# A change to a kernel

A Trainium2 kernel in raw Bass. Each change is traced through the code before it is run; then its result is given, and at the end why.

## The inputs

From the reference program:

~~~python
kernel_name = 'mk_decoder_postln_d1_seqx_r8_986c12'
~~~

The reference program's inputs, by name, type and shape:

~~~text
x: float32 [8, 128, 512]
ctx_4096: float32 [8, 128, 512]
mask_BxSxS2_ff0: float32 [8, 128, 128]
L0_attn_w_qkv: float32 [1536, 512]
L0_attn_b_qkv: float32 [1536]
L0_attn_w_out: float32 [512, 512]
L0_attn_b_out: float32 [512]
L0_xattn_wq: float32 [512, 4096]
L0_xattn_wk: float32 [512, 1024]
L0_xattn_wv: float32 [512, 1024]
L0_xattn_wo: float32 [4096, 512]
L0_ffn_gate_w: float32 [512, 8]
L0_ffn_up_w: float32 [512, 1024]
L0_ffn_down_w: float32 [1024, 512]
L0_ffn_fc1_w: float32 [512, 256]
L0_ffn_fc2_w: float32 [256, 512]
L0_ffn_expert_w: float32 [256, 256]
L0_ffn_ln_gamma: float32 [512]
L0_ffn_ln_beta: float32 [512]
~~~

## The kernel

This version passes the check below. Parts that the changes do not touch are left out, as marked.

~~~python
from contextlib import ExitStack
import concourse.bass as bass
from concourse import mybir
F32 = mybir.dt.float32
F32R = mybir.dt.float32r
ALU = mybir.AluOpType
ACT = mybir.ActivationFunctionType
AX = mybir.AxisListType
P = 128
B = 8
S = 128
D = 512
C = D // P
NT = B * S
HALF = NT // 2
HS = 32
DH = D // HS
HG = 4
NG = 8
# ... lines 20 to 26 left out
def layer_norm(eng, z, out, stats, moments, rstd, sems, count):
    s_stats, s_moments, s_var, s_rstd = sems
    eng.bn_stats(stats, z).then_inc(s_stats, 1)
    eng.wait_ge(s_stats, count)
    eng.bn_aggr(moments, stats).then_inc(s_moments, 1)
    eng.wait_ge(s_moments, count)
    eng.tensor_scalar(moments[:, 1:2], moments[:, 1:2], EPS, None, ALU.add).then_inc(s_var, 1)
    eng.wait_ge(s_rstd, count)
    return eng.tensor_scalar(out, z, moments[:, 0:1], rstd, ALU.subtract, ALU.mult)
def inverse_root(eng, moments, rstd, power, sems, count):
    eng.wait_ge(sems[2], count)
    eng.tensor_tensor(rstd, moments[:, 1:2], power, ALU.pow).then_inc(sems[3], 1)
class Turn:
    def __init__(self, nc, ctx, name, x_nat, ident, power):
        sb = lambda s, shape: ctx.enter_context(nc.sbuf_tensor(f"{name}_norm_{s}", shape, F32))
        sem = lambda s: ctx.enter_context(nc.semaphore(f"{name}_norm_{s}"))
        self.x, self.ident, self.power = x_nat, ident, power
        self.xT = self.banks = None
        self.stats, self.moments, self.rstd = sb("stats", [P, B, 6]), sb("moments", [P, B, 2]), sb("rstd", [P, B])
        self.s_stats, self.s_moments, self.s_var, self.s_rstd = sem("stats"), sem("moments"), sem("var"), sem("rstd")
# ... lines 47 to 66 stand in the diff
        n = len(self.banks)
        if b >= n:
            eng.wait_ge(self.s_lo, b - n + 1)
        for c in range(C):
            mm = eng.transpose(self.banks[b % n][:, c * S:(c + 1) * S], self.x[:, b, c * P:(c + 1) * P], self.ident)
        mm.then_inc(self.s_tp, 1)
    def _tile(self, b, part):
        bank = self.banks[b % len(self.banks)][:, :].rearrange("p (c s) -> p c s", c=C)
        return bank, self.xT[part][:, :, b * S:(b + 1) * S]
    def hi(self, eng, b):
        eng.wait_ge(self.s_tp, b + 1)
        bank, out = self._tile(b, 0)
        eng.activation(out, bank, ACT.Copy).then_inc(self.s_hi, 1)
    def lo(self, eng, b):
# ... lines 81 to 86 stand in the diff
    BASE = {"exp": 0, "fc2": 1, "fc1": 3}
    def __init__(self, nc, ctx, stage, w, cT, sources):
        sem = lambda s: ctx.enter_context(nc.semaphore(f"next_{s}"))
        self.stage, self.w, self.sources = stage, w, sources
        self.up = [t.rearrange("p c (h n) -> p (c h) n", h=2) for t in cT]
        self.s_piece = [sem(f"piece{i}") for i in range(self.RING)]
        self.s_hi, self.s_lo = sem("hi"), [sem("lo_pool"), sem("lo_vector")]
    def place(self, kind, j, lo):
        return self.up[lo][:, j, :] if kind == "up" else self.w[lo][:, self.BASE[kind] + j, :]
    def on_vector(self, n):
        return n % 3 == 2
    def wait_split(self, eng, count):
        for i in range(2):
            wait(eng, self.s_lo[i], sum(self.on_vector(n) == bool(i) for n in range(count)))
    def load(self, eng, n):
        kind, j = self.PIECES[n]
        self.wait_split(eng, n - self.RING + 1)
        eng.dma_start(self.stage[:, n % self.RING, :], self.sources[kind][:, j, :]).then_inc(self.s_piece[n % self.RING], 16)
    def hi(self, eng, n):
        eng.wait_ge(self.s_piece[n % self.RING], 16 * (n // self.RING + 1))
        eng.activation(self.place(*self.PIECES[n], 0), self.stage[:, n % self.RING, :], ACT.Copy).then_inc(self.s_hi, 1)
    def lo(self, eng, n):
        eng.wait_ge(self.s_hi, n + 1)
        eng.tensor_tensor(self.place(*self.PIECES[n], 1), self.stage[:, n % self.RING, :],
                          self.place(*self.PIECES[n], 0).bitcast(F32), ALU.subtract)\
           .then_inc(self.s_lo[self.on_vector(n)], 1)
def wait(eng, sem, value):
    if not isinstance(value, int) or value > 0:
        eng.wait_ge(sem, value)
def load_heads(eng, b, pair, q, k, qs, kd, s_load):
    cs, tok = slice(4 * pair, 4 * pair + 4), bass.ts(b, S)
    eng.dma_start(qs[:, cs, :].bitcast(F32), q[:, cs, tok].bitcast(F32)).then_inc(s_load[pair], 16)
# ... lines 119 to 125 stand in the diff
    pieces = [(kind, c, 0) for c in range(C) for kind in ("x", "w")] + \
             [("w", c, 1) for c in range(C)] + [("x", c, 1) for c in range(C)] + \
             [("w", c, 2) for c in range(C)]
    at = {p: n for n, p in enumerate(pieces)}
    tiles = [("qk", m, h) for h, part in ((0, 0), (0, 1), (1, 0), (1, 1)) for m in range(part * C, part * C + C)] + \
            [("v", b, 0) for b in range(B)]
    order = tiles
    Q_DONE = 3 * C
    BANKS = 4
# ... lines 135 to 141 stand in the diff
        bv = sb("bv", [P, D])
        val = sb("val", [P, 2, D])
        acc = [ctx.enter_context(nc.psum_tensor(f"A_acc{i}", [P, D], F32)) for i in range(BANKS)]
        s_piece = [sem(f"piece{i}") for i in range(RING)]
        s_alibi, s_x, s_xb, s_zero = sem("alibi"), sem("x"), sem("xb"), sem("zero")
        s_bias, s_hi, s_lo, s_acc = sem("bias"), sem("hi"), sem("lo"), sem("acc")
        s_val, s_vhi, s_vlo = sem("val"), sem("vhi"), sem("vlo")
        block = ctx.enter_context(nc.Block())
        def weights(part, c, lo):
            return kd[:, (0 if part == 1 else C) + c, 4 * lo:4 * lo + 4, :].rearrange("p r s -> p (r s)")
        def place(piece, lo):
            kind, c, n = piece
            return weights(n, c, lo) if kind == "w" else xT[lo][:, c, n * D:(n + 1) * D]
        AHEAD = 12
        def pieces_with(i):
            return [AHEAD + i] if i < C else [AHEAD + C + i - Q_DONE - 1] if 0 <= i - Q_DONE - 1 < C else []
        @block.sync
        def _(eng):
            for n, piece in enumerate(pieces):
# ... lines 161 to 167 stand in the diff
                    eng.dma_start(bv[:, :], bv_d).then_inc(s_bias, 16)
                if n == AHEAD:
# ... lines 170 to 189 stand in the diff
                src = val[:, i % 2, :]
                if kind == "qk":
                    dst = (q if m < C else k)[:, 2 * (m % C), h * HALF:(h + 1) * HALF]
                else:
                    dst = vhl[:, m, :, 0:DH]
                    src = src.rearrange("p (h d) -> p h d", d=DH)
                eng.activation(dst, src, ACT.Copy).then_inc(s_vhi, 1)
# ... lines 197 to 203 left out
        def _(eng):
            def chunk(i, c):
                kind, m, h = order[i]
                if kind == "qk":
                    eng.wait_ge(s_lo, max(at["w", c, m // C], at["x", c, h]) + 1)
                    st = [weights(m // C, c, j)[:, m % C * P:(m % C + 1) * P] for j in range(2)]
                    mv = [t[:, c, h * HALF:(h + 1) * HALF] for t in xT]
                else:
                    eng.wait_ge(s_lo, at["w", c, 2] + 1)
# ... lines 213 to 222 left out
                for c in range(C):
                    chunk(i, c)
        @block.vector
# ... lines 226 to 232 stand in the diff
                eng.wait_ge(s_acc, i + 1)
                if i >= 2:
                    eng.wait_ge(s_vlo, i - 1)
# ... lines 236 to 238 left out
                if kind == "v":
                    eng.tensor_tensor(out, acc[i % BANKS][:, :], bv[:, :], ALU.add).then_inc(s_val, 1)
                elif m < C:
                    eng.tensor_scalar(out, acc[i % BANKS][:, :], bqk[:, m:m + 1], DH ** -0.5,
                                      ALU.add, ALU.mult).then_inc(s_val, 1)
                else:
                    eng.tensor_scalar(out, acc[i % BANKS][:, :], bqk[:, m:m + 1], None,
                                      ALU.add).then_inc(s_val, 1)
            for n in range(AHEAD):
                piece_lo(n)
            for i in range(len(order)):
# ... lines 250 to 252 left out
                if i == 4 * C:
                    eng.memset(kd[:, 0:C, :, :].bitcast(F32), 0.0).then_inc(s_zero, 1)
        @block.gpsimd
        def _(eng):
            for i, (kind, m, h) in enumerate(order):
                eng.wait_ge(s_vhi, i + 1)
                src = val[:, i % 2, :]
                if kind == "qk":
                    t = q if m < C else k
                    hi, lo = (t[:, 2 * (m % C) + j, h * HALF:(h + 1) * HALF] for j in range(2))
                else:
                    src = src.rearrange("p (h d) -> p h d", d=DH)
                    hi, lo = vhl[:, m, :, 0:DH], vhl[:, m, :, DH:2 * DH]
                eng.tensor_tensor(lo, src, hi.bitcast(F32), ALU.subtract).then_inc(s_vlo, 1)
                if i % 2 == 1 and i // 2 in range(2, 2 + B):
# ... lines 268 to 274 stand in the diff
    LOADS = 16 * (8 + 1)
    with ExitStack() as ctx:
        sb = lambda name, shape, dt=F32: ctx.enter_context(nc.sbuf_tensor("B_" + name, shape, dt))
        pb = lambda name: ctx.enter_context(nc.psum_tensor("B_" + name, [P, D], F32))
        sem = lambda name: ctx.enter_context(nc.semaphore("B_" + name))
        wout = [sb("wout" + s, [P, C, D], F32R) for s in ("h", "l")]
        prob = sb("prob", [P, 4, HG * S])
        pT = [sb("pT" + s, [P, 2, HG * S], F32R) for s in ("h", "l")]
        top = sb("top", [P, 2, HG])
# ... lines 284 to 295 left out
        s_zero, s_wst, s_whi, s_wlo = sem("zero"), sem("wst"), sem("whi"), sem("wlo")
        s_sc, s_top, s_ntop, s_exp = sem("sc"), sem("top"), sem("ntop"), sem("exp")
        s_tp, s_phi, s_plo, s_pv = sem("tp"), sem("phi"), sem("plo"), sem("pv")
        s_rden, s_ohl, s_oadd, s_o = sem("rden"), sem("ohl"), sem("oadd"), sem("o")
        s_ot, s_ohi, s_olo, s_y, s_z = sem("ot"), sem("ohi"), sem("olo"), sem("y"), sem("z")
        block = ctx.enter_context(nc.Block())
        SPLIT = [(0, 4), (0, 7), (1, 1), (1, 3)]
        def live(b, G, lag=0):
# ... lines 304 to 316 left out
        def _(eng):
            def load(b, pair):
                eng.wait_ge(s_sc, NG * (b - 1) + PAIR * (pair + 1))
                load_heads(eng, b, pair, q, k, qs, kd, s_load)
            eng.wait_ge(s_zero, 1)
            load_heads(eng, 0, 1, q, k, qs, kd, s_load)
            for pair in range(2):
                load(1, pair)
# ... lines 325 to 330 stand in the diff
            for c in range(C):
# ... lines 332 to 338 stand in the diff
                n = NG * b + G
                if G in (0, 4) and follows(b):
                    eng.wait_ge(s_pv, n - LV)
                    wait(eng, s_oadd, 2 * b - 2 + G // 4)
                    eng.activation(ohl[:, :, :],
                                   ov[G // 4][:, :].rearrange("p (h t d) -> p h t d", t=2, d=DH)[:, :, 1, :],
                                   ACT.Copy).then_inc(s_ohl, 1)
                if G == 6 and follows(b):
                    eng.wait_ge(s_ot, b)
                    wait(eng, s_y, b - 1)
                    eng.activation(oT[0][:, :, :], ot[:, :].rearrange("p (c s) -> p c s", c=C),
                                   ACT.Copy).then_inc(s_ohi, 1)
                if live(b, G, LT):
                    eng.wait_ge(s_tp, n - LT + 1)
                    wait(eng, s_pv, n - LT - 1)
                    eng.activation(pT[0][:, G % 2, :], tp[G % 2][:, :], ACT.Copy).then_inc(s_phi, 1)
# ... lines 355 to 369 left out
        def _(eng):
            def step(b, G):
# ... lines 372 to 412 left out
                if G == 7 and follows(b):
# ... lines 414 to 416 left out
                    eng.wait_ge(s_wlo, C)
# ... lines 418 to 423 left out
        def _(eng):
            def step(b, G):
                n = NG * b + G
                if live(b, G):
                    eng.wait_ge(s_sc, n + 1)
                    wait(eng, s_tp, n - 3)
                    eng.memset(carrier[:, :], 0.0)
# ... lines 431 to 437 stand in the diff
                    eng.tensor_scalar(ntop[:, G % 4, :], top[:, G % 2, :], -1.0, None, ALU.mult).then_inc(s_ntop, 1)
                if G in (0, 4) and live(b, G, 1):
                    half = 1 - G // 4
                    eng.wait_ge(s_exp, n)
                    eng.reciprocal(rden[:, 16 * half:16 * half + 16],
                                   total[:, 16 * half:16 * half + 16]).then_inc(s_rden, 1)
                if G in (0, 4) and follows(b):
                    half, done = G // 4, 2 * b - 1 + G // 4
# ... lines 446 to 448 left out
                    eng.tensor_tensor(o[:, heads, :],
                                      ov[half][:, :].rearrange("p (h t d) -> p h t d", t=2, d=DH)[:, :, 0, :],
                                      ohl[:, :, :], ALU.add).then_inc(s_oadd, 1)
# ... lines 452 to 465 left out
                if isinstance(b, int) and (b, G) in SPLIT:
                    c = SPLIT.index((b, G))
                    eng.wait_ge(s_whi, c + 1)
                    eng.tensor_tensor(wout[1][:, c, :], wst[:, :], wout[0][:, c, :].bitcast(F32),
                                      ALU.subtract).then_inc(s_wlo, 1)
                if G == 7 and follows(b):
# ... lines 472 to 486 stand in the diff
    with ExitStack() as ctx:
        sb = lambda name, shape, dt=F32: ctx.enter_context(nc.sbuf_tensor("C_" + name, shape, dt))
        pb = lambda name: ctx.enter_context(nc.psum_tensor("C_" + name, [P, D], F32))
        sem = lambda name: ctx.enter_context(nc.semaphore("C_" + name))
        pair = lambda name, shape: [sb(name + s, shape, F32R) for s in ("h", "l")]
        q = pair("q", [P, Q, NT])
        k = sb("k", [P, B, 2, S], F32R)
        v = pair("v", [P, B, P])
        wo = pair("wo", [P, Q, D])
# ... lines 496 to 498 left out
        t1 = sb("t1", [P, 2, D])
        t2 = sb("t2", [P, 2, D])
        trig = sb("trig", [P, 4, S])
        mask = sb("mask", [P, B, S])
        carrier = sb("carrier", [P, 1])
        top, ntop = sb("top", [P, 2, Q]), sb("ntop", [P, 2, Q])
        total, rden = sb("total", [P, 2, Q]), sb("rden", [P, 2, Q])
        sc = ctx.enter_context(nc.psum_tensor("C_sc", [P, 2, 2, 2, S], F32))
# ... lines 507 to 513 stand in the diff
        s_vt, s_vp, s_vhi, s_vlo = sem("vt"), sem("vp"), sem("vhi"), sem("vlo")
        s_sc, s_top, s_ntop, s_exp, s_rden, s_norm = sem("sc"), sem("top"), sem("ntop"), sem("exp"), sem("rden"), sem("norm")
        s_tp, s_phi, s_plo, s_pv, s_ohi, s_olo = sem("tp"), sem("phi"), sem("plo"), sem("pv"), sem("ohi"), sem("olo")
        s_y, s_add, s_masked = sem("y"), sem("add"), sem("masked")
        NX = 2 * C
        FIRST = NX + TILES
        vt = t2[:, V % 2, :]
        norm.xT, norm.banks = xT, [tp, ov, yb, vp]
# ... lines 522 to 547 left out
        def slot(what):
            kind, j = what
            return (FIRST + (j if kind == "wo" else Q + j)) % RING
        def next_pieces(g, s):
            first = 3 * (B * g + s - NS + 4) if isinstance(g, int) else -1
            return range(first, min(first + 3, len(weights.PIECES))) if first >= 0 else ()
        def landed(eng, g, what):
            kind, j = what
            at = FIRST + (j if kind == "wo" else Q + j)
# ... lines 557 to 570 stand in the diff
                    if j < RING:
                        eng.wait_ge(s_wlo, lo_of(g, j + 1))
                    elif j < PER - 1:
                        h = j - RING
                        eng.wait_ge(s_wolo[h // 2], 2 * g + h % 2 + 1)
                    else:
                        eng.wait_ge(s_wlo, lo_of(g + 1, 0))
                    src = wo_d[bass.ds(g, 1), :, j, :] if j < Q else \
                        wq_d[bass.ds(g + 1, 1), :, j - Q, :] if j < Q + K else (wk_d if j == Q + K else wv_d)[bass.ds(g + 1, 1)]
                    eng.dma_start(stage[:, slot(what), :], src.rearrange("a p n -> (a p) n")).then_inc(s_piece[slot(what)], 16)
# ... lines 581 to 584 left out
            eng.wait_ge(s_wlo, TILES * G)
# ... lines 586 to 589 left out
        def split_target(what):
            kind, j = what
            return [t[:, j, :] for t in (wo if kind == "wo" else w)]
        @block.scalar
        def _(eng):
            def tile_hi(H, half, j):
                r = 5 * H + j
                eng.wait_ge(s_sum, r + 1)
                eng.activation(where(half, j)[0], t1[:, j % 2, :].rearrange("p (b s) -> p b s", s=S),
                               ACT.Copy).then_inc(s_qhi, 1)
            def value_out(H):
                eng.wait_ge(s_pj, TILES * H + V + 1)
                eng.wait_ge(s_sum, 5 * H + V - 1)
# ... lines 603 to 607 left out
            def step(g, s):
                n = B * g + s
                H = half_cycle(g, s)
                u, half = s % 4, 1 - s // 4
# ... lines 612 to 629 left out
                if live(g, s, 2):
                    eng.wait_ge(s_pv, n - 1)
                    wait(eng, s_y, n - 2)
                    eng.activation(o[0][:, :], ov[:, :], ACT.Copy).then_inc(s_ohi, 1)
                for what in splits(g, s):
                    landed(eng, g, what)
                    if what[0] == "wo":
                        wait(eng, s_y, B * g)
                    else:
                        eng.wait_ge(s_pj, TILES * (2 * g + 1) + what[1] + 1)
                    eng.activation(split_target(what)[0], stage[:, slot(what), :], ACT.Copy).then_inc(s_whi, 1)
                if projects(g, s) and u == 3:
                    value_out(H)
                for n in next_pieces(g, s):
# ... lines 644 to 660 stand in the diff
        def _(eng):
            def project(H, g, half, j):
                i = TILES * H + j
                eng.wait_ge(s_whi, PER * g + j + 1)
                eng.wait_ge(s_wlo, lo_of(g, j))
# ... lines 666 to 682 left out
            def step(g, s):
                n = B * g + s
                H = half_cycle(g, s)
                u, half = s % 4, 1 - s // 4
# ... lines 687 to 722 left out
                    if u == 2:
                        eng.wait_ge(s_vlo, 2 * g + 1 + s // 4)
                    mm = product(eng, ov[:, :], [t[:, (s - 2) % B, :] for t in v], [t[:, :] for t in pT], True, True)
                    mm.then_inc(s_pv, 1)
# ... lines 727 to 739 stand in the diff
        @block.vector
        def _(eng):
            def rotate(H, j):
                r = 5 * H + j
                bank = pj[j % 2]
                cos, sin = (trig[:, 2 * (j == K) + i, :].unsqueeze(1).broadcast_to([P, 4, S]) for i in range(2))
                split = lambda t: t.rearrange("p (b s) -> p b s", b=4)
                eng.wait_ge(s_pj, TILES * H + j + 1)
# ... lines 748 to 753 left out
            def step(g, s):
                n = B * g + s
                H = half_cycle(g, s)
                u, half = s % 4, 1 - s // 4
# ... lines 758 to 764 left out
                if live(g, s):
# ... lines 766 to 779 left out
                    last.then_inc(s_top, 1)
                    eng.wait_ge(s_top, n + 1)
                    wait(eng, s_exp, n - 1)
                    eng.tensor_scalar(ntop[:, s % 2, :], top[:, s % 2, :], -1.0, None, ALU.mult).then_inc(s_ntop, 1)
# ... lines 784 to 788 left out
                if live(g, s, 3):
                    m = n - 3
                    b = (s - 3) % B
                    eng.wait_ge(s_y, m + 1)
                    eng.tensor_tensor(y[:, b, :], yb[:, :], y[:, b, :], ALU.add).then_inc(s_add, 1)
# ... lines 794 to 799 stand in the diff
                for what in splits(g, s):
                    if what in (("wo", 0), ("wo", 1)):
                        eng.wait_ge(s_whi, TILES + PER * g + what[1] + 1)
                        hi, lo = split_target(what)
                        eng.tensor_tensor(lo, stage[:, slot(what), :], hi.bitcast(F32), ALU.subtract).then_inc(s_wolo[0], 1)
                if projects(g, s):
                    for j in STEPS[u]:
                        if j < V:
                            rotate(H, j)
# ... lines 809 to 824 stand in the diff
                r = 5 * H + j
                eng.wait_ge(s_cos, r + 1)
                eng.wait_ge(s_sin, r + 1)
                eng.tensor_tensor(t1[:, j % 2, :], t1[:, j % 2, :], t2[:, j % 2, :], ALU.add).then_inc(s_sum, 1)
            def tile_lo(H, half, j):
                eng.wait_ge(s_qhi, 5 * H + j + 1)
                hi, lo = where(half, j)
                eng.tensor_tensor(lo, t1[:, j % 2, :].rearrange("p (b s) -> p b s", s=S), hi.bitcast(F32),
                                  ALU.subtract).then_inc(s_qlo, 1)
            def step(g, s):
                n = B * g + s
                H = half_cycle(g, s)
                u, half = s % 4, 1 - s // 4
                if live(g, s, 1):
                    eng.wait_ge(s_rden, n)
                    e = prob[:, (s - 1) % 2, :].rearrange("p (h s) -> p h s", h=Q)
                    eng.tensor_tensor(e, e, rden[:, (s - 1) % 2, :].unsqueeze(2).broadcast_to([P, Q, S]),
                                      ALU.mult).then_inc(s_norm, 1)
                if projects(g, s):
                    for j in STEPS.get(u - 1, ()):
                        if j < V:
                            tile_lo(H, half, j)
                for what in splits(g, s):
                    if what not in (("wo", 0), ("wo", 1)):
                        kind, j = what
                        eng.wait_ge(s_whi, TILES + PER * g + (j if kind == "wo" else Q + j) + 1)
                        hi, lo = split_target(what)
                        eng.tensor_tensor(lo, stage[:, slot(what), :], hi.bitcast(F32),
                                          ALU.subtract).then_inc(s_wolo[1] if kind == "wo" else s_wlo, 1)
                if projects(g, s):
                    for j in STEPS[u]:
                        if j < V:
                            tile_sum(H, j)
# ... lines 858 to 872 stand in the diff
    E = 8
    RING = 5
    MT = M + L
    BANKS = 3
    with ExitStack() as ctx:
        sb = lambda name, shape, dt=F32: ctx.enter_context(nc.sbuf_tensor("D_" + name, shape, dt))
        pb = lambda name: ctx.enter_context(nc.psum_tensor("D_" + name, [P, D], F32))
        sem = lambda name: ctx.enter_context(nc.semaphore("D_" + name))
# ... lines 881 to 894 left out
        stats, moments, rstd = sb("stats", [P, 6]), sb("moments", [P, 2]), sb("rstd", [P, 1])
# ... lines 896 to 898 left out
        s_piece = [sem(f"piece{i}") for i in range(RING)]
        s_small = sem("small")
        s_hi, s_lo, s_ghi, s_glo = sem("hi"), sem("lo"), sem("ghi"), sem("glo")
# ... lines 902 to 907 left out
        norm.xT, norm.banks = xT, [dn[0], dn[1], rt, gt]
# ... lines 909 to 913 left out
        def dest(t):
            kind, m, h = t
# ... lines 916 to 932 left out
        def _(eng):
# ... lines 934 to 941 left out
            def tile_hi(i):
                t = tiles[i]
                hi = dest(t)[0]
# ... lines 945 to 989 left out
        def _(eng):
            def tile(i):
                kind, m, h = tiles[i]
# ... lines 993 to 1052 left out
        def _(eng):
            def piece_lo(n):
                eng.wait_ge(s_hi, n + 1)
                hi, lo = (t[:, n, :] for t in wdown)
# ... lines 1057 to 1065 left out
            def tile_lo(i):
                t = tiles[i]
                hi, lo = dest(t)
                eng.wait_ge(s_thi, i + 1)
                src = sq[:, rank(i) % 2, :] if t[0] == "up" else acc[i % BANKS][:, :]
                eng.tensor_tensor(lo, src, hi.bitcast(F32), ALU.subtract).then_inc(s_tlo, 1)
            def sequence(b):
                eng.wait_ge(s_gcopy, b + 1)
                eng.tensor_tensor(logit[:, :], gt[:, 0:E], glo[:, :], ALU.add).then_inc(s_logit, 1)
# ... lines 1075 to 1077 left out
                eng.tensor_tensor(route[:, :], best[:, 0:1], best[:, 1:2], ALU.add).then_inc(s_route, 1)
# ... lines 1079 to 1081 left out
                eng.scalar_tensor_tensor(out=z[:, 0, :], in0=rt[:, :], scalar=route[:, 0:1], in1=shared[:, :],
                                         op0=ALU.mult, op1=ALU.add).then_inc(s_z, 1)
                eng.wait_ge(s_z, b + 1)
                wait(eng, s_res, b)
                layer_norm(eng, z[:, 0, :], z[:, 1, :], stats[:, :], moments[:, :], rstd[:, :], ln_sems,
                           2 * b + 1).then_inc(s_ln1, 1)
            def finish(b):
                eng.wait_ge(s_beta, b + 1)
                eng.tensor_tensor(x2[:, b, :], x2[:, b, :], z[:, 1, :], ALU.add).then_inc(s_res, 1)
                eng.wait_ge(s_res, b + 1)
                layer_norm(eng, x2[:, b, :], x2[:, b, :], stats[:, :], moments[:, :], rstd[:, :], ln_sems,
                           2 * b + 2).then_inc(s_ln2, 1)
            eng.wait_ge(s_ghi, 1)
            eng.tensor_tensor(ghl[:, :, E:2 * E], gate[:, :].rearrange("p (c e) -> p c e", c=C),
# ... lines 1096 to 1101 stand in the diff
                piece_lo(n)
                square(L + n)
                if n == 1:
                    for b in range(4, B):
                        norm.lo(eng, b)
# ... lines 1107 to 1120 left out
                        tile_lo(i - 1)
                    tile_lo(i)
            for b in range(4, B):
                sequence(b)
# ... lines 1125 to 1130 stand in the diff
                eng.wait_ge(s_ln1, b + 1)
                eng.tensor_tensor(z[:, 1, :], z[:, 1, :], gamma[:, :], ALU.mult).then_inc(s_gamma, 1)
                eng.wait_ge(s_gamma, b + 1)
                eng.tensor_tensor(z[:, 1, :], z[:, 1, :], beta[:, :], ALU.add).then_inc(s_beta, 1)
                inverse_root(eng, moments[:, :], rstd[:, :], power, ln_sems, 2 * b + 2)
def decoder_layer(nc, x_nat, xT0, ctxT, mask, wqkvT, bqk, bv, woutT, bout, wq, wk, wv, wo, gate, up, down, fc1, fc2,
                  expT, gamma, beta, alibi_d, trig, ident_d, out):
    with ExitStack() as ctx:
        sb = lambda name, shape, dt=F32: ctx.enter_context(nc.sbuf_tensor(name, shape, dt))
        ident = sb("ident", [P, P])
        power = sb("power", [P, 1])
        x1 = sb("x", [P, B, D])
        s_ident = ctx.enter_context(nc.semaphore("ident_landed"))
        norms = [Turn(nc, ctx, n, x1, ident[:, :], power[:, :]) for n in ("first", "second")]
        with nc.Block() as block:
            @block.sync
            def _(eng):
                eng.dma_start(ident[:, :], ident_d).then_inc(s_ident, 16)
                eng.wait_ge(s_ident, 16)
# ... lines 1150 to 1171 stand in the diff
    slopes = (1.0 / np.power(np.float32(2.0), np.arange(1, HS + 1, dtype=np.float32) * np.float32(8 / HS))).astype(np.float32)
    bias = slopes[:, None] * np.arange(1 - S, 1, dtype=np.float32)[None, :]
    causal = np.arange(S)[:, None] >= np.arange(S)[None, :]
    alibi = np.where(causal[:, None, :], bias[None], np.float32(-1e9)).astype(np.float32)
# ... lines 1176 to 1181 left out
    trig = np.stack([cos / scale, sin / scale, cos, sin], 1).astype(np.float32)
    return alibi, trig, np.eye(P, dtype=np.float32)
def kernel(**inputs):
# ... lines 1185 to 1188 left out
    rows = lambda w: w.reshape(-1, P, w.shape[1]).transpose(1, 0, 2)
    spread = lambda v: np.broadcast_to(v[None, :], (P, v.shape[0]))
    pre, xp, fp = "L0_attn_", "L0_xattn_", "L0_ffn_"
    alibi, trig, ident = tables()
    bqkv = a[pre + "b_qkv"]
    arrays = {
# ... lines 1195 to 1205 left out
        "wv": a[xp + "wv"].reshape(C, P, NG, P).transpose(2, 1, 0, 3).reshape(NG, P, C * P),
        "wo": a[xp + "wo"].reshape(NG, HG, P, D).transpose(0, 2, 1, 3),
        "gate": rows(a[fp + "gate_w"]).reshape(P, -1),
        "up": rows(a[fp + "up_w"]).reshape(P, 2 * C, D),
        "down": rows(a[fp + "down_w"]),
        "fc1": rows(a[fp + "fc1_w"]).reshape(P, 2, D),
        "fc2": rows(a[fp + "fc2_w"]),
# ... lines 1213 to 1219 stand in the diff
    arrays = {n + "_dram": np.ascontiguousarray(v) for n, v in arrays.items()}
    nc = bacc.Bacc("TRN2", target_bir_lowering=False, num_devices=1)
    args = [nc.dram_tensor(n, v.shape, mybir.dt.from_np(v.dtype), kind="ExternalInput").ap() for n, v in arrays.items()]
    args.append(nc.dram_tensor("out_dram", (B, S, D), F32, kind="ExternalOutput").ap())
# ... lines 1224 to 1226 left out
~~~

## The check

Each version is built for the chip and then run in the instruction-level simulator with its race detector on. The run must end, and the outputs must be finite and agree with the reference within bounds. A version can fail by a data race, a semaphore race, a deadlock, NaN or inf, wrong values, a read of memory that it has not written, or a refusal by the build. The simulator fills memory that was never written with NaN and refuses most reads of bytes that still belong to an earlier tile.

## Change 1, to the kernel above

~~~diff
--- before.py
+++ after.py
@@ -47,20 +47,22 @@
         self.s_row, self.s_tp, self.s_hi, self.s_lo = sem("row"), sem("tp"), sem("hi"), sem("lo")
     def statistics(self, eng, b):
         eng.bn_stats(self.stats[:, b, :], self.x[:, b, :]).then_inc(self.s_stats, 1)
-    def finish(self, eng):
-        eng.wait_ge(self.s_stats, B)
-        for b in range(B):
+    def finish(self, eng, half):
+        rows = range(4 * half, 4 * half + 4)
+        eng.wait_ge(self.s_stats, 4 * half + 4)
+        for b in rows:
             eng.bn_aggr(self.moments[:, b, :], self.stats[:, b, :]).then_inc(self.s_moments, 1)
-        eng.wait_ge(self.s_moments, B)
-        var = self.moments[:, :, 1]
+        eng.wait_ge(self.s_moments, 4 * half + 4)
+        var = self.moments[:, 4 * half:4 * half + 4, 1]
         eng.tensor_scalar(var, var, EPS, None, ALU.add).then_inc(self.s_var, 1)
-        eng.wait_ge(self.s_rstd, 1)
-        for b in range(B):
+        eng.wait_ge(self.s_rstd, half + 1)
+        for b in rows:
             eng.tensor_scalar(self.x[:, b, :], self.x[:, b, :], self.moments[:, b, 0:1], self.rstd[:, b:b + 1],
                               ALU.subtract, ALU.mult).then_inc(self.s_row, 1)
-    def roots(self, eng):
-        eng.wait_ge(self.s_var, 1)
-        eng.tensor_tensor(self.rstd[:, :], self.moments[:, :, 1], self.power.broadcast_to([P, B]),
+    def roots(self, eng, half):
+        eng.wait_ge(self.s_var, half + 1)
+        rows = slice(4 * half, 4 * half + 4)
+        eng.tensor_tensor(self.rstd[:, rows], self.moments[:, rows, 1], self.power.broadcast_to([P, 4]),
                           ALU.pow).then_inc(self.s_rstd, 1)
     def transpose(self, eng, b):
         eng.wait_ge(self.s_row, b + 1)
@@ -81,6 +83,18 @@
         eng.wait_ge(self.s_hi, b + 1)
         bank, out = self._tile(b, 1)
         eng.tensor_tensor(out, bank, self._tile(b, 0)[1].bitcast(F32), ALU.subtract).then_inc(self.s_lo, 1)
+class FirstPieces:
+    RING = 5
+    PIECES = [("w", j) for j in range(5)] + [("ctx", c) for c in range(C)] + [("w", 5)] + \
+             [("ctx", C + c) for c in range(C)]
+    def __init__(self, nc, ctx, stage, ctxT_d, wq_d, wk_d, wv_d):
+        self.stage, self.ctxT_d = stage, ctxT_d
+        self.w_d = [wq_d[0, :, j, :] for j in range(HG)] + [wk_d[0], wv_d[0]]
+        self.s_piece = [ctx.enter_context(nc.semaphore(f"first_piece{i}")) for i in range(self.RING)]
+    def load(self, eng, n):
+        kind, j = self.PIECES[n]
+        src = self.w_d[j] if kind == "w" else self.ctxT_d[:, j % C, j // C * HALF:(j // C + 1) * HALF]
+        eng.dma_start(self.stage[:, n % self.RING, :], src).then_inc(self.s_piece[n % self.RING], 16)
 class NextWeights:
     RING = 5
     PIECES = [("exp", 0), ("fc2", 0), ("fc2", 1)] + [("up", c) for c in range(2 * C)] + [("fc1", c) for c in range(2)]
@@ -119,7 +133,7 @@
     for r in range(8):
         rows = slice(r * DH, (r + 1) * DH)
         eng.dma_start(kd[rows, cs, r, :].bitcast(F32), k[rows, cs, tok].bitcast(F32)).then_inc(s_load[pair], 16)
-def project_self(nc, xT_d, wqkv_d, bqk_d, bv_d, alibi_d, x_d, bout_d, q, k, vhl, alibi, x1, qs, kd, s_load):
+def project_self(nc, xT_d, wqkv_d, bqk_d, bv_d, alibi_d, x_d, bout_d, q, k, vhl, slots, x1, qs, kd, s_load):
     RING = 8
     NX = C * 2
     NW = C * 3
@@ -135,7 +149,6 @@
     with ExitStack() as ctx:
         sb = lambda name, shape, dt=F32: ctx.enter_context(nc.sbuf_tensor("A_" + name, shape, dt))
         sem = lambda name: ctx.enter_context(nc.semaphore("A_" + name))
-        stage = alibi.rearrange("p (n h) s -> p n (h s)", n=RING)
         xT = [sb("xT" + s, [P, C, NT], F32R) for s in ("h", "l")]
         bout = sb("bout", [P, D])
         bqk = sb("bqk", [P, 2 * C])
@@ -161,7 +174,7 @@
                 if n >= RING:
                     eng.wait_ge(s_lo, n - RING + 1)
                 src = xT_d if piece[0] == "x" else wqkv_d
-                eng.dma_start(stage[:, n % RING, :], src[:, piece[1], piece[2] * D:(piece[2] + 1) * D])\
+                eng.dma_start(slots[n % RING], src[:, piece[1], piece[2] * D:(piece[2] + 1) * D])\
                    .then_inc(s_piece[n % RING], 16)
                 if n == RING:
                     eng.dma_start(bqk[:, :], bqk_d).then_inc(s_bias, 16)
@@ -170,20 +183,20 @@
                     eng.dma_start(bout[:, :], bout_d).then_inc(s_x, 16)
                     eng.dma_start(x1[:, :, :], x_d).then_inc(s_x, 16)
             eng.wait_ge(s_lo, len(pieces))
-            for c in range(C):
-                eng.dma_start(alibi[:, c * 8:(c + 1) * 8, :], alibi_d[:, c * 8:(c + 1) * 8, :]).then_inc(s_alibi, 16)
+            for n in range(NG):
+                eng.dma_start(slots[n], alibi_d[:, n, :]).then_inc(s_alibi, 16)
             eng.wait_ge(s_zero, 1)
             eng.wait_ge(s_vhi, 4 * C)
             eng.wait_ge(s_vlo, 4 * C)
             load_heads(eng, 0, 0, q, k, qs, kd, s_load)
-            eng.wait_ge(s_alibi, 16 * C)
+            eng.wait_ge(s_alibi, 16 * NG)
         @block.scalar
         def _(eng):
             def piece_hi(n):
                 eng.wait_ge(s_piece[n % RING], 16 * (n // RING + 1))
                 if pieces[n][0] == "w" and pieces[n][2] == 2:
                     eng.wait_ge(s_acc, Q_DONE)
-                eng.activation(place(pieces[n], 0), stage[:, n % RING, :], ACT.Copy).then_inc(s_hi, 1)
+                eng.activation(place(pieces[n], 0), slots[n % RING], ACT.Copy).then_inc(s_hi, 1)
             def tile_hi(i):
                 kind, m, h = order[i]
                 eng.wait_ge(s_val, i + 1)
@@ -226,7 +239,7 @@
         def _(eng):
             def piece_lo(n):
                 eng.wait_ge(s_hi, n + 1)
-                eng.tensor_tensor(place(pieces[n], 1), stage[:, n % RING, :], place(pieces[n], 0).bitcast(F32),
+                eng.tensor_tensor(place(pieces[n], 1), slots[n % RING], place(pieces[n], 0).bitcast(F32),
                                   ALU.subtract).then_inc(s_lo, 1)
             def tile(i):
                 kind, m, h = order[i]
@@ -268,7 +281,7 @@
                     b = i // 2 - 2
                     eng.wait_ge(s_x, 32)
                     eng.tensor_tensor(x1[:, b, :], x1[:, b, :], bout[:, :], ALU.add).then_inc(s_xb, 1)
-def attend_self(nc, wout_d, ident, q, k, vhl, alibi, x1, qs, kd, s_load, norm):
+def attend_self(nc, wout_d, ident, q, k, vhl, slots, x1, qs, kd, s_load, norm, first):
     LT, LV = 2, 4
     NS = B * NG
     PAIR = NG // 2
@@ -325,6 +338,9 @@
             with eng.Fori(2, B) as b:
                 for pair in range(2):
                     load(b, pair)
+            eng.wait_ge(s_top, NS - 3)
+            for n in range(first.RING):
+                first.load(eng, n)
         @block.gpsimd
         def _(eng):
             eng.memset(kd[:, C:2 * C, :, :].bitcast(F32), 0.0).then_inc(s_zero, 1)
@@ -332,7 +348,7 @@
                 if c:
                     eng.wait_ge(s_wlo, c)
                 eng.dma_start(wst[:, :], wout_d[:, c, :]).then_inc(s_wst, 16)
-            norm.roots(eng)
+            norm.roots(eng, 0)
         @block.scalar
         def _(eng):
             def step(b, G):
@@ -431,7 +447,7 @@
                     for h in range(HG):
                         last = eng.tensor_tensor_reduce(
                             prob[:, G % 4, h * S:(h + 1) * S], sc[G % 2][:, h * S:(h + 1) * S],
-                            alibi[:, HG * G + h, :], 1.0, -3e38, ALU.add, ALU.max, top[:, G % 2, h:h + 1])
+                            slots[G][:, h * S:(h + 1) * S], 1.0, -3e38, ALU.add, ALU.max, top[:, G % 2, h:h + 1])
                     last.then_inc(s_top, 1)
                     eng.wait_ge(s_top, n + 1)
                     wait(eng, s_exp, n - 3)
@@ -472,15 +488,16 @@
                     eng.wait_ge(s_y, b)
                     row = x1[:, bass.ds(b - 1, 1), :].rearrange("p a d -> p (a d)")
                     eng.tensor_tensor(row, yb[:, :], row, ALU.add).then_inc(s_z, 1)
-                if isinstance(b, int) and b == B:
+                if isinstance(b, int) and b == B and G < 7:
                     eng.wait_ge(s_z, G + 1)
                     norm.statistics(eng, G)
+                    if G == 3:
+                        norm.finish(eng, 0)
             loop(eng, step)
-            norm.finish(eng)
-def attend_cross(nc, ctxT_d, wq_d, wk_d, wv_d, wo_d, mask_d, trig_d, ident, xT, cT, w, stage, y, norm, next_norm, weights):
+def attend_cross(nc, first, wq_d, wk_d, wv_d, wo_d, mask_d, trig_d, ident, xT, cT, w, stage, y, norm, next_norm, weights):
     G, Q = NG, HG
     NS = G * B
-    RING = 5
+    RING = first.RING
     STEPS = {0: (0, 1), 1: (2,), 2: (3, 4), 3: (5,)}
     K, V, TILES = 4, 5, 6
     PER = 10
@@ -507,7 +524,7 @@
         tp, ov, yb, vp = pb("tp"), pb("ov"), pb("yb"), pb("vp")
         pj = [pb("pj0"), pb("pj1")]
         s_const = sem("const")
-        s_piece = [sem(f"piece{i}") for i in range(RING)]
+        s_piece = first.s_piece
         s_whi, s_wlo, s_wolo = sem("whi"), sem("wlo"), [sem("wolo0"), sem("wolo1")]
         s_chi, s_clo = sem("chi"), sem("clo")
         s_pj, s_cos, s_sin, s_sum, s_qhi, s_qlo = sem("pj"), sem("cos"), sem("sin"), sem("sum"), sem("qhi"), sem("qlo")
@@ -557,14 +574,12 @@
             eng.wait_ge(s_piece[at % RING], 16 * (at // RING + 1 + (PER // RING) * g))
         @block.sync
         def _(eng):
-            for n in range(FIRST):
-                wait(eng, s_clo if n - RING < NX else s_wlo, n - RING + 1 if n - RING < NX else n - RING - NX + 1)
-                src = ctxT_d[:, n % C, n // C * HALF:(n // C + 1) * HALF] if n < NX else \
-                    (wq_d[0, :, n - NX, :] if n < NX + K else (wk_d if n == NX + K else wv_d)[0])
-                eng.dma_start(stage[:, n % RING, :], src).then_inc(s_piece[n % RING], 16)
-                if n == 0:
-                    eng.dma_start(trig[:, :, :], trig_d).then_inc(s_const, 16)
-                    eng.dma_start(mask[:, :, :], mask_d).then_inc(s_const, 16)
+            eng.dma_start(trig[:, :, :], trig_d).then_inc(s_const, 16)
+            eng.dma_start(mask[:, :, :], mask_d).then_inc(s_const, 16)
+            for n in range(RING, FIRST):
+                kind, j = first.PIECES[n - RING]
+                eng.wait_ge(s_wlo if kind == "w" else s_clo, j + 1)
+                first.load(eng, n)
             def cycle(g, last=False):
                 for j in range(Q if last else PER):
                     what = ("wo", j) if j < Q else ("w", j - Q)
@@ -644,17 +659,24 @@
                     if n == 0:
                         eng.wait_ge(s_pj, 2 * TILES * G)
                     weights.hi(eng, n)
-            for n in range(NX):
+            def first_hi(n):
+                kind, j = first.PIECES[n]
                 eng.wait_ge(s_piece[n % RING], 16 * (n // RING + 1))
-                eng.activation(cT[0][:, n % C, n // C * HALF:(n // C + 1) * HALF], stage[:, n % RING, :],
-                               ACT.Copy).then_inc(s_chi, 1)
-                norm.hi(eng, n)
-            for j in range(TILES):
-                n = NX + j
-                eng.wait_ge(s_piece[n % RING], 16 * (n // RING + 1))
-                eng.activation(w[0][:, j, :], stage[:, n % RING, :], ACT.Copy).then_inc(s_whi, 1)
+                if kind == "w":
+                    eng.activation(w[0][:, j, :], stage[:, n % RING, :], ACT.Copy).then_inc(s_whi, 1)
+                else:
+                    eng.activation(cT[0][:, j % C, j // C * HALF:(j // C + 1) * HALF], stage[:, n % RING, :],
+                                   ACT.Copy).then_inc(s_chi, 1)
+            for b in range(4):
+                norm.hi(eng, b)
+            for n in range(RING):
+                first_hi(n)
             for j in range(V):
                 tile_hi(0, 0, j)
+                for n in {0: (5, 6), 1: (7, 8, 9), 2: (10, 11), 3: (12, 13)}.get(j, ()):
+                    first_hi(n)
+            for b in range(4, B):
+                norm.hi(eng, b)
             value_out(0)
             loop(eng, step)
         @block.tensor
@@ -727,13 +749,16 @@
                 if projects(g, s):
                     for j in STEPS[u]:
                         project(H, g + s // 4, half, j)
-            for b in range(B):
+            for b in range(4):
                 norm.transpose(eng, b)
-            eng.wait_ge(norm.s_lo, C)
+            eng.wait_ge(norm.s_lo, 4)
             for j in range(TILES):
                 if j == K:
                     eng.wait_ge(s_clo, C)
                 project(0, 0, 0, j)
+                if j == K:
+                    for b in range(4, B):
+                        norm.transpose(eng, b)
             eng.wait_ge(norm.s_lo, B)
             eng.wait_ge(s_clo, NX)
             loop(eng, step)
@@ -794,6 +819,8 @@
                     if isinstance(g, int) and m >= NS - B:
                         eng.wait_ge(s_add, m + 1)
                         next_norm.statistics(eng, b)
+                        if b == 3:
+                            next_norm.finish(eng, 0)
                 if live(g, s, 2):
                     eng.wait_ge(s_ohi, n - 1)
                     eng.tensor_tensor(o[1][:, :], ov[:, :], o[0][:, :].bitcast(F32), ALU.subtract).then_inc(s_olo, 1)
@@ -809,16 +836,24 @@
                 for n in next_pieces(g, s):
                     if weights.on_vector(n):
                         weights.lo(eng, n)
-            for n in range(NX):
-                eng.wait_ge(s_chi, n + 1)
-                hi, lo = (t[:, n % C, n // C * HALF:(n // C + 1) * HALF] for t in cT)
+            def ctx_lo(j):
+                eng.wait_ge(s_chi, j + 1)
+                hi, lo = (t[:, j % C, j // C * HALF:(j // C + 1) * HALF] for t in cT)
+                n = first.PIECES.index(("ctx", j))
                 eng.tensor_tensor(lo, stage[:, n % RING, :], hi.bitcast(F32), ALU.subtract).then_inc(s_clo, 1)
-                norm.lo(eng, n)
+            for b in range(4):
+                norm.lo(eng, b)
+            norm.statistics(eng, B - 1)
+            norm.finish(eng, 1)
             eng.wait_ge(s_const, 32)
             for j in range(V):
                 rotate(0, j)
+                if j < 4:
+                    ctx_lo(2 * j)
+                    ctx_lo(2 * j + 1)
+            for b in range(4, B):
+                norm.lo(eng, b)
             loop(eng, step)
-            next_norm.finish(eng)
         @block.gpsimd
         def _(eng):
             def tile_sum(H, j):
@@ -858,15 +893,22 @@
                 for n in next_pieces(g, s):
                     if not weights.on_vector(n):
                         weights.lo(eng, n)
-            for j in range(TILES):
+            def first_lo(j):
                 eng.wait_ge(s_whi, j + 1)
-                eng.tensor_tensor(w[1][:, j, :], stage[:, (NX + j) % RING, :], w[0][:, j, :].bitcast(F32),
+                n = first.PIECES.index(("w", j))
+                eng.tensor_tensor(w[1][:, j, :], stage[:, n % RING, :], w[0][:, j, :].bitcast(F32),
                                   ALU.subtract).then_inc(s_wlo, 1)
+            for j in range(V):
+                first_lo(j)
+                if j == 1:
+                    norm.roots(eng, 1)
             for j in range(V):
                 tile_sum(0, j)
                 tile_lo(0, 0, j)
+                if j == 1:
+                    first_lo(V)
             loop(eng, step)
-            next_norm.roots(eng)
+            next_norm.roots(eng, 0)
 def feed_forward(nc, down_d, gate_d, gamma_d, beta_d, power, xT, w, stage, x2, norm, weights, out_d):
     M = 8
     L = 2
@@ -1096,6 +1138,7 @@
                               ghl[:, :, 0:E].bitcast(F32), ALU.subtract).then_inc(s_glo, 1)
             for b in range(4):
                 norm.lo(eng, b)
+            norm.finish(eng, 1)
             tile_lo(0)
             tile_lo(1)
             for n in range(M):
@@ -1125,6 +1168,7 @@
                 finish(b)
         @block.gpsimd
         def _(eng):
+            norm.roots(eng, 1)
             eng.wait_ge(s_small, 48)
             for b in range(B):
                 inverse_root(eng, moments[:, :], rstd[:, :], power, ln_sems, 2 * b + 1)
@@ -1150,22 +1194,24 @@
             @block.vector
             def _(eng):
                 eng.memset(power[:, :], -0.5)
+        stage = sb("stage", [P, FirstPieces.RING, D])
+        first = FirstPieces(nc, ctx, stage, ctxT, wq, wk, wv)
         with ExitStack() as self_ctx:
-            ssb = lambda name, shape: self_ctx.enter_context(nc.sbuf_tensor(name, shape, F32R))
+            ssb = lambda name, shape, dt=F32R: self_ctx.enter_context(nc.sbuf_tensor(name, shape, dt))
             q, k = (ssb(n, [P, 2 * C, NT]) for n in ("q", "k"))
             vhl = ssb("vhl", [P, B, HS, 2 * DH])
-            alibi = self_ctx.enter_context(nc.sbuf_tensor("alibi", [P, HS, S], F32))
+            rest = ssb("alibi_rest", [P, NG - FirstPieces.RING, D], F32)
+            slots = [stage[:, n, :] for n in range(FirstPieces.RING)] + \
+                    [rest[:, n, :] for n in range(NG - FirstPieces.RING)]
             qs = ssb("qs", [P, 2 * C, S])
             kd = ssb("kd", [P, 2 * C, 8, S])
             s_load = [self_ctx.enter_context(nc.semaphore(f"heads_loaded{i}")) for i in range(2)]
-            project_self(nc, xT0, wqkvT, bqk, bv, alibi_d, x_nat, bout, q, k, vhl, alibi, x1, qs, kd, s_load)
-            attend_self(nc, woutT, ident[:, :], q, k, vhl, alibi, x1, qs, kd, s_load, norms[0])
-        xT = [sb("xT" + s, [P, C, NT], F32R) for s in ("h", "l")]
-        cT = [sb("cT" + s, [P, C, NT], F32R) for s in ("h", "l")]
+            project_self(nc, xT0, wqkvT, bqk, bv, alibi_d, x_nat, bout, q, k, vhl, slots, x1, qs, kd, s_load)
+            attend_self(nc, woutT, ident[:, :], q, k, vhl, slots, x1, qs, kd, s_load, norms[0], first)
+        xT, cT = ([sb(n + s, [P, C, NT], F32R) for s in ("h", "l")] for n in ("xT", "cT"))
         w = [sb("w" + s, [P, 6, D], F32R) for s in ("h", "l")]
-        stage = sb("stage", [P, 5, D])
         weights = NextWeights(nc, ctx, stage, w, cT, {"exp": expT, "fc2": fc2, "up": up, "fc1": fc1})
-        attend_cross(nc, ctxT, wq, wk, wv, wo, mask, trig, ident[:, :], xT, cT, w, stage, x1, norms[0], norms[1], weights)
+        attend_cross(nc, first, wq, wk, wv, wo, mask, trig, ident[:, :], xT, cT, w, stage, x1, norms[0], norms[1], weights)
         feed_forward(nc, down, gate, gamma, beta, power[:, :], xT, w, stage, x1, norms[1], weights, out)
 def tables():
     import numpy as np
@@ -1213,7 +1259,7 @@
         "expT": rows(a[fp + "expert_w"].T).reshape(P, 1, D),
         "gamma": spread(a[fp + "ln_gamma"]),
         "beta": spread(a[fp + "ln_beta"]),
-        "alibi": alibi,
+        "alibi": alibi.reshape(S, NG, HG * S),
         "trig": trig,
         "ident": ident,
     }
~~~

### Trace

1. Hunks in order.
 - `Turn.finish` and `roots` take a half: waits on s_stats 4/8, s_moments 4/8, s_var 1/2, s_rstd 1/2, and slices of moments and rstd.
 - New `FirstPieces`: 14 pieces over 5 stage slots, semaphores `first_piece0..4`.
 - `project_self` stages through `slots` instead of `alibi`; alibi arrives as 8 DMAs of [P, 512], with wait `16 * NG`.
 - `attend_self`: sync prefetches pieces 0..4 after `s_top >= NS - 3`; gpsimd runs `roots(eng, 0)`; alibi is read as `slots[G]`; vector takes statistics of rows 0..6 and `finish(eng, 0)` at G == 3.
 - `attend_cross`: the ring order becomes w0..w4, ctx0..3, w5, ctx4..7; sync, scalar, tensor, vector and gpsimd prologues change; row 7 statistics and `finish(eng, 1)` move here; `next_norm.finish(eng, 0)` goes inside vector's step and `next_norm.roots(eng, 0)` stays after gpsimd's loop.
 - `feed_forward` gets `finish(eng, 1)` and `roots(eng, 1)`.
 - `decoder_layer` allocates stage early, plus `alibi_rest`. The host reshapes alibi.

2. Space. Old alibi was 32*128*4 = 16384 bytes per partition. Now stage is 5*512*4 = 10240 and rest is 3*2048 = 6144, the same total in the self phase. The cross phase holds the same stage as before. No growth.

3. Alibi layout. Head HG*G+h at [S] columns becomes group G, columns h*128..; `alibi.reshape(S, NG, HG * S)` keeps that order, and `slots[G][:, h * S:(h + 1) * S]` reads it. The 8 loads give 128 = `16 * NG`. Matches.

4. Does the prefetch overwrite alibi groups 0..4 too early? Group 4 is last read at n = 8*7+4 = 60, whose s_top increment makes 61 = NS - 3. The reads are on vector, whose `last.then_inc(s_top, 1)` follows all heads. The line `eng.wait_ge(s_top, NS - 3)` closes it.

5. First half of `norms[0]`. Vector at b = 8, G = 0..3 makes s_stats 4; the aggregates make s_moments 4; s_var goes to 1; gpsimd `norm.roots(eng, 0)` needs only s_var 1 after its weight DMAs, which wait for s_wlo 1..3 from SPLIT steps at b = 0 and 1. Those come long before, so s_rstd 1 arrives and no cycle exists. Row 7 is added at G == 7; its statistics follow on vector in the next Block.

6. Second half of `norms[0]`. Vector does norm.lo(0..3), then `statistics(7)` (s_stats 8) and `finish(eng, 1)`. Gpsimd reaches `roots(eng, 1)` after first_lo(0), first_lo(1), which need s_whi 2; scalar gives that after norm.hi(0..3). Tensor transposes rows 4..7 after project j == 4, with s_row 8. These progress.

7. Ring order in the cross prologue. Slots: pieces 0..4 = w0..w4 in slots 0..4; 5..8 = ctx0..3 in slots 0..3; 9 = w5 in slot 4; 10..13 = ctx4..7 in slots 0..3. Sync runs n = 5..13 and waits for the occupant `first.PIECES[n - RING]`: n = 5..9 wait for s_wlo 1..5, n = 10..13 wait for s_clo 1..4. Each of those overwrites is guarded by the right counter.

8. What guards the next five loads? `cycle` starts with wo pieces: `slot` gives (14 + j) % 5, so wo0 → slot 4, wo1 → 0, wo2 → 1, wo3 → 2. Their guard is unchanged: `if j < RING: eng.wait_ge(s_wlo, lo_of(g, j + 1))`. The body of `lo_of` is left out; its uses (`project` waiting on tile j, `lo_of(g + 1, 0)` for the tenth piece) fit TILES*g + j + 1. Formerly pieces 9..13 were w1..w5, so this wait named exactly the occupants. Now the occupants are w5, ctx4, ctx5, ctx6, ctx7.

9. By hand for g = 0. After issuing n = 13 sync has seen s_wlo 5 and s_clo 4. wo0 waits for s_wlo 2: already met. wo1 waits for 3, wo2 for 4, wo3 for 5: all met. So wo1 is issued into slot 0 while piece 10 (ctx4) has had no reader's completion awaited, and not even its own landing. The Trainium skill's page on DMA says two DMAs through the same engine are not ordered, and only the completion semaphore is an order. Slots 1 and 2 repeat this.

10. Could some transitive edge save it? s_clo 4 comes from vector's ctx_lo(3), after s_chi 4, which is scalar's first_hi(8). first_hi(9) reads slot 4 after that; first_hi(10), first_hi(11) come after tile_hi(2). Vector's ctx_lo(4) comes after rotate(0, 2). None precedes the wo1 issue. Even if `lo_of` returned 6 for every j at g = 0, s_wlo counts only w pieces, and first_lo(5) does not follow ctx_lo(4..7). Old code passed s_clo 8 before reaching n = 13's successors; the new loop stops at 4. The lines 581 to 584 that call `cycle` are unseen, but they are unchanged. The slot writes are unordered against the ctx4 load and its scalar and vector reads: a data race. The wait of 48 on s_piece[0] could also be fed by both DMAs' increments.

11. `next_norm` in the cross loop. `finish(eng, 0)` fires at b == 3, m = 59, n = 62 (g = 7, s = 6), and waits for s_rstd 1. Gpsimd gives that only in `next_norm.roots(eng, 0)` after `loop(eng, step)`. At its step 64 gpsimd waits `eng.wait_ge(s_rden, n)`, i.e. row 63's denominator, which depends on the exp that needs vector's s_ntop 64 from step 63. Vector is still inside step 62. That is a closed cycle: a deadlock near the end of the cross phase, independent of who issues the reciprocal.

12. `feed_forward`: `roots(eng, 1)` at gpsimd's head waits for s_var 2, given by vector's `finish(eng, 1)` after norm.lo(0..3). Statistics of all 8 rows were taken in cross, so s_stats 8 holds. No objection there.

13. Weighing. Two faults stand. The stage-slot overwrite by wo0..wo3 occurs in the cross prologue, needs no rare timing, and is met first. The s_rstd cycle would stop the run only at step 62 of 64. The race detector is expected to report the stage slots as a data race; a report on the shared piece semaphore is the nearest alternative, the deadlock the next.

Verdict before the run: it fails with a data race (chance of passing: 3 in 100).

### Result

The version failed with a data race.

~~~text
RaceCondition: Single-core race (core 0)
WRITE(stage) without proper synchronization with prior op READ(stage) which is Pool instruction #54, but this WRITE is only synchronized with Pool instructions through #52. The current op is SDMA packets on HWDGE queue of SP (qSPDynamicHW) engines 0,1,2,3,4,5,6,7,8,9,10,11,12,13,14,15 (#193 on engine 0).
Prior Instruction I-5804 :  PL TensorTensor wait:S[C_whi]>=6 out=[dt.float32r@wl_set+2560:[[3072, 128], [1, 512]]] in=[dt.float32@stage_set+2048:[[2560, 128], [1, 512]], dt.float32@wh_set+2560:[[3072, 128], [1, 512]]] op=AluOpType.subtract  update:S[C_wlo]++1
Current Instruction I-2547 :  SP DMACopy wait:S[C_wlo]>=2 out=[dt.float32@stage_set+2048:[[2560, 128], [1, 512]]] in=[dt.float32@wo_dram_set:[[2048, 128], [1, 512]]] queue=qSPDynamicHW mode=Copy oob_is_err=True cce_op=AluOpType.bypass single_packet=False ant_dge_precooked=True  update:S[first_piece4]+=16
~~~

## Trying a fix

Steps 8 to 10 found it: offset 2048 is slot 4, I-5804 reads w5 there and brings C_wlo to 6, while wo0's I-2547 waits for 2. Waits for all prologue splits cover the other slots too. Step 11's s_rstd cycle is mended on gpsimd.

~~~diff
--- before.py
+++ after.py
@@ -581,4 +581,6 @@
                 eng.wait_ge(s_wlo if kind == "w" else s_clo, j + 1)
                 first.load(eng, n)
+            eng.wait_ge(s_wlo, TILES)
+            eng.wait_ge(s_clo, NX)
             def cycle(g, last=False):
                 for j in range(Q if last else PER):
@@ -876,4 +878,6 @@
                     eng.tensor_tensor(e, e, rden[:, (s - 1) % 2, :].unsqueeze(2).broadcast_to([P, Q, S]),
                                       ALU.mult).then_inc(s_norm, 1)
+                if isinstance(g, int) and n == NS - 2:
+                    next_norm.roots(eng, 0)
                 if projects(g, s):
                     for j in STEPS.get(u - 1, ()):
@@ -909,5 +913,4 @@
                     first_lo(V)
             loop(eng, step)
-            next_norm.roots(eng, 0)
 def feed_forward(nc, down_d, gate_d, gamma_d, beta_d, power, xT, w, stage, x2, norm, weights, out_d):
     M = 8
~~~

Counts 6 and 8 cover the last readers of all five slots, and no prologue split needs a wo piece. At n = 62 gpsimd supplies s_norm 62 before roots, so vector can likely reach s_var 1 and then receive s_rstd 1. The unseen order of vector's rden and probability-split lines is the main risk, with feed_forward's unseen transposes next. No space is added. Chance of passing: 82 in 100.

The patched version passed the check.

The pass confirms that waits for s_wlo 6 and s_clo 8 remove the reported race in the simulator; the patched version was not run on a chip. The patch cures the fault with more order than needed: wo0 enters slot 4, so s_wlo 6 would do, yet it now waits for ctx4..ctx7 too. The moved `next_norm.roots(eng, 0)` keeps the early half but was not tested alone, and its placement rests partly on left-out vector lines.

## Why change 1 failed

The rule, from the code and the message: a slot's overwrite must be ordered after every read of its current occupant, and a guard that counts w pieces fits only while the counts that it waits for come after those reads.

Before the change the prologue's order ended in w1..w5, so waits of 2..6 named the occupants of the next five loads, and sync had already passed s_clo 8. From g = 1 the preceding cycle ends in w1..w5 again, so the old formula fits there.

A chip could be harmed: the code holds no other order, and the Trainium skill's architecture page calls unsynchronised concurrent access to the same memory a real hazard. The failing version was not run on one.

The trace in hindsight. The forecast before the first run was right. Steps 8 and 9 decided it: the occupants changed while the guard did not. Step 9 follows wo1 in slot 0; the reported pair is wo0 in slot 4, which step 13 includes. Step 8 counts five loads but lists four: the fifth, `("w", 0)`, enters slot 3 over ctx7 after waiting only for s_wlo 6. Step 13's "step 62 of 64" is false: row 63 reaches `live(g, s, 3)` at n = 66, so there are at least 67 steps. The guess about the left-out `lo_of` is borne out for `lo_of(0, 1)` by the printed wait of 2. Step 11's deadlock was not shown by a run; the patched version lacks that cycle, because gpsimd now calls `next_norm.roots(eng, 0)` at n = 62 inside `step`.

To carry over. When a prologue's ring order changes, list the occupants left in the slots and recheck the steady loop's first waits against each one's last reader. When a wait moves inside a loop, check that its producer is not still behind that loop on another engine.
